# A change to a kernel

A Trainium2 kernel in raw Bass. Each change is traced through the code before it is run; then its result is given, and at the end why.

## The inputs

From the reference program:

~~~python
kernel_name = 'mk_conv_seq_d2_conv_nchw512_r2_a267be'
~~~

The reference program's inputs, by name, type and shape:

~~~text
x: float32 [8, 256, 32, 32]
L0_conv_gamma: float32 [256]
L0_conv_beta: float32 [256]
L0_conv_w_qkv: float32 [768, 256]
L0_conv_b_qkv: float32 [768]
L0_conv_w_proj: float32 [256, 256]
L0_conv_b_proj: float32 [256]
L1_conv_gn_w: float32 [256]
L1_conv_gn_b: float32 [256]
L1_conv_qkv_w: float32 [768, 256]
L1_conv_proj_w: float32 [256, 256]
L1_conv_proj_b: float32 [256]
~~~

## The kernel

This version passes the check below. Parts that the changes do not touch are left out, as marked.

~~~python
from contextlib import ExitStack
import numpy as np
import concourse.bass as bass
from concourse import mybir
F32 = mybir.dt.float32
F32R = mybir.dt.float32r
ALU = mybir.AluOpType
ACT = mybir.ActivationFunctionType
AX = mybir.AxisListType
LAYERS, B, C, S = 2, 8, 256, 1024
HEADS, GROUPS = 8, 32
EPS = 1e-5
HD = C // HEADS
SCALE = float(HD) ** -0.5
P = 128
CT = C // P
HG = HEADS // CT
NT = S // P
HALF = 512
NH = S // HALF
BLOCKS = LAYERS * B
SLOTS = BLOCKS * CT
UNITS = NH * NT * HG
KROWS = 3 * HD
MROW = KROWS
POOLED = 7
ADDS = POOLED - 1
POOLED_LAST = 4
QUARTERS = 2 * NH
STAGE_DMAS = 2 * 3
MAX_BANKS = 3
MAX_GROUP = HG * NH
LEAD = 4
AHEAD = NT * HG + LEAD
LATER = 1
PV_AT = 3
DENSE_AT = 1
SUMS_AT = 10
ROW_AT = 7
DIVIDE_AT = (1, 2, 2, 3)
BREAK_AT = 36
STATS_AT = (23, 26, 28, 33)
GN_AT = 51
NORMALISE_AT = (13, 17, 25, 29)
LOOP_FROM, LOOP_SLOTS = 1, 4
LOOPS = (SLOTS - 4) // LOOP_SLOTS
class Slot:
    def __init__(self, n, j, phase):
        self.n, self.j = n, j
        self.g = phase % 2
        self.qk = phase % 2
        self.v = (phase // 2) % 2
        self.phase = phase
def plain(n):
    return Slot(n, n // 2, n % 4)
def looped(i, k):
    return Slot(LOOP_SLOTS * i + LOOP_FROM + k, 2 * i + (LOOP_FROM + k) // 2, (LOOP_FROM + k) % 4)
def run_slots(eng, slot):
    slot(plain(0), first=True)
    with eng.Fori(0, LOOPS) as i:
        for k in range(LOOP_SLOTS):
            slot(looped(i, k))
    for n in range(LOOP_FROM + LOOPS * LOOP_SLOTS, SLOTS):
        slot(plain(n), has_next=n + 1 < SLOTS, has_second=n + 2 < SLOTS, has_third=n + 3 < SLOTS)
def max_unit_at(n, u):
    w = AHEAD + u
    return (n, w) if w < UNITS else (n + 1, w - UNITS)
def max_row_at(n, u):
    e = (AHEAD + u - ROW_AT) // MAX_GROUP
    return (n, e) if e < NT else (n + 1, e - NT)
def max_bank(u):
    if u < BREAK_AT:
        return u % MAX_BANKS
    return 1 if u == BREAK_AT else (u - 1) % MAX_BANKS
def attention_layers(nc, x, w_qkv, w_proj, pars, bias_v, bias_proj, ident_in, group_in, out):
    nc.disable_value_cache = True
    ctx = ExitStack()
    with ctx:
        def sb(name, shape, dt=F32):
            return ctx.enter_context(nc.sbuf_tensor(name, shape, dt))
        def bank(name):
            return ctx.enter_context(nc.psum_tensor(name, [P, HALF], F32))
        def sem(name):
            return ctx.enter_context(nc.semaphore(name))
        between = nc.dram_tensor("between", [B, CT, P, S], F32).ap()
# ... lines 86 to 90 left out
        ident = sb("ident", [P, P])
# ... lines 92 to 107 left out
        stage = {w: sb("stage_" + w, [P, S], F32R) for w in ("qh", "ql", "kh", "kl")}
        qs = [sb(f"qs{b}", [P, HG, S], F32R) for b in range(2)]
        ks = [sb(f"ks{b}", [P, HG, S], F32R) for b in range(2)]
        v = [sb(f"v{b}", [P, NT, C]) for b in range(2)]
        pt = [sb(f"pt{b}", [P, HG, HALF]) for b in range(4)]
        acc = [sb(f"acc{b}", [P, HG, HALF]) for b in range(NH)]
        raw_max = sb("raw_max", [P, 2, NT // NH, NH])
        neg_max = sb("neg_max", [P, 2, NT // NH])
        raw = sb("raw", [P, HALF])
        turned = sb("turned", [P, HALF])
        rden = sb("rden", [P, HALF // HD])
        att = sb("att", [P, CT, S])
        res = sb("res", [P, CT * NH, HALF])
# ... lines 121 to 124 left out
        ps_a = bank("ps_a")
# ... lines 126 to 130 left out
        stored = sem("stored")
        staged = [sem(f"staged_head{h}") for h in range(HG)]
# ... lines 133 to 143 left out
        qkl_done = sem("qkl_done")
# ... lines 145 to 147 left out
        proj_done = sem("proj_done")
        sm_ready = sem("sm_ready")
        max_done = sem("max_done")
        neg_done = sem("neg_done")
        mrow_ready = sem("mrow_ready")
        mrow_done = sem("mrow_done")
        st_ready = sem("st_ready")
        exp_done = sem("exp_done")
        pv_done = sem("pv_done")
# ... lines 157 to 164 left out
        def _(sp):
            def load_block(layer, src, image, parity):
                for ct in range(CT):
                    sp.dma_start(xn[parity][:, ct, :], src[image, ct]).then_inc(x_loaded, 16)
                sp.dma_start(par[:, parity, :], pars[layer]).then_inc(x_loaded, 16)
            def load_weights(layer):
                sp.dma_start(wq[:, :, :], w_qkv[layer]).then_inc(weights, 16)
                sp.dma_start(bv[:, :], bias_v[layer]).then_inc(weights, 16)
            def load_residual(layer, src, image):
                for ct in range(CT):
                    sp.dma_start(res[:, NH * ct:NH * ct + NH, :],
                                 src[image, ct].rearrange("p (h s) -> p h s", h=NH)).then_inc(res_loaded, 16)
                sp.dma_start(bp[:, :], bias_proj[layer]).then_inc(res_loaded, 16)
            def store_block(dst, j, image):
                for piece in range(CT * NH):
                    sp.wait_ge(proj_done, CT * NH * j + piece + 1)
                    h, ct = piece // CT, piece % CT
                    sp.dma_start(dst[image, ct][:, h * HALF:(h + 1) * HALF],
                                 res[:, NH * ct + h, :]).then_inc(stored, 16)
            def stage_slot(n, b):
                sp.wait_ge(qkl_done, 4 * n + 4)
                for h in range(HG):
                    for dst, parts in ((ks[b], ("kh", "kl", "kh")), (qs[b], ("qh", "qh", "ql"))):
                        for r, part in enumerate(parts):
                            sp.dma_start(dst[HD * r:HD * (r + 1), h, :].bitcast(F32),
                                         stage[part][HD * h:HD * (h + 1), :].bitcast(F32)).then_inc(staged[h], 16)
            load_block(0, x, 0, 0)
            sp.dma_start(group[:, :], group_in).then_inc(loaded, 16)
            sp.dma_start(ident[:, :], ident_in).then_inc(loaded, 16)
            load_weights(0)
            sp.wait_ge(x_loaded, 48)
            load_block(0, x, 1, 1)
            sp.dma_start(wp[:, :, :], w_proj[0]).then_inc(wproj_loaded, 16)
            stage_slot(0, 0)
            stage_slot(1, 1)
            def body(i, next_layer, done_layer):
                nsrc = x if next_layer == 0 else between
                dsrc, ddst = (x, between) if done_layer == 0 else (between, out)
                for k in range(LOOP_SLOTS):
                    s = looped(i, k)
                    if isinstance(i, int) and s.n == 2 * B - 2:
                        sp.wait_ge(qk_ready, 4 * 2 * B)
                        sp.wait_ge(v_done, 4 * B)
                        load_weights(1)
                        sp.wait_ge(weights, 64)
                    if s.g == 1:
                        sp.wait_ge(qkl_done, 4 * (2 * s.j + 2))
                        load_block(next_layer, nsrc, s.j + 2 - B * next_layer, s.v)
                    sp.wait_ge(st_ready, UNITS * s.n)
                    stage_slot(s.n + 1, 1 - s.qk)
                    if s.g == 1:
                        if not (isinstance(s.j, int) and s.j == 0):
                            sp.wait_ge(stored, 16 * CT * NH * s.j)
                        load_residual(done_layer, dsrc, s.j - B * done_layer)
                        continue
                    store_block(ddst, s.j - 1, s.j - 1 - B * done_layer)
                    if isinstance(i, int) and s.j == B:
                        sp.dma_start(wp[:, :, :], w_proj[1]).then_inc(wproj_loaded, 16)
                        sp.wait_ge(wproj_loaded, 32)
            turn = B // 2 - 1
            body(0, 0, 0)
# ... lines 226 to 228 left out
            with sp.Fori(turn + 1, LOOPS) as i:
                body(i, 1, 1)
            for n in range(LOOP_FROM + LOOPS * LOOP_SLOTS, SLOTS):
                s = plain(n)
                if n + 1 < SLOTS:
                    sp.wait_ge(st_ready, UNITS * n)
                    stage_slot(n + 1, 1 - s.qk)
                if s.g == 1:
                    sp.wait_ge(stored, 16 * CT * NH * s.j)
                    load_residual(1, between, s.j - B)
                else:
                    store_block(out, s.j - 1, s.j - 1 - B)
            store_block(out, BLOCKS - 1, B - 1)
            sp.wait_ge(stored, 16 * CT * NH * BLOCKS)
        @block.tensor
        def _(pe):
            def aux_free(mrows, sums, stats_done=None):
                if not (isinstance(mrows, int) and mrows == 0):
                    pe.wait_ge(mrow_done, mrows)
                if not (isinstance(sums, int) and sums == 0):
                    pe.wait_ge(norm_done, sums)
                if stats_done is not None:
                    pe.wait_ge(gm_done, stats_done)
            def scores_t(s, u):
                hf, t, h = u // (NT * HG), u // HG % NT, u % HG
                if not (isinstance(s.n, int) and UNITS * s.n + u < 2):
                    pe.wait_ge(exp_done, UNITS * s.n + u - 1)
                if t == 0:
                    pe.wait_ge(mrow_done, NT * s.n + HG * hf + h + 1)
                pe.matmul(ps_t[u % 2][:, :], ks[s.qk][0:KROWS + 1, h, t * P:(t + 1) * P],
                          qs[s.qk][0:KROWS + 1, h, hf * HALF:(hf + 1) * HALF],
                          start=True, stop=True).then_inc(st_ready, 1)
            def scores_for_max(slot_n, slot_qk, u):
                n, w = max_unit_at(slot_n, u)
                b = slot_qk if w >= AHEAD else 1 - slot_qk
                hf, h, t, kf = w // (NT * HG), w // MAX_GROUP % HG, w // NH % (NT // NH), w % NH
                if w % MAX_GROUP == 0 and hf == 0:
                    pe.wait_ge(staged[h], 16 * STAGE_DMAS * (n + 1))
                back = next(k for k in range(1, UNITS) if max_bank((u - k) % UNITS) == max_bank(u))
                if not isinstance(n, int) or UNITS * n + w >= back:
                    pe.wait_ge(max_done, UNITS * n + w - back + 1)
                c = hf * HALF + t * P
                pe.matmul(ps_m[max_bank(u)][:, :], qs[b][0:KROWS, h, c:c + P],
                          ks[b][0:KROWS, h, kf * HALF:(kf + 1) * HALF],
                          start=True, stop=True).then_inc(sm_ready, 1)
            def max_rows(n, e, sums, stats_done=None):
                pe.wait_ge(neg_done, NT * n + e + 1)
                aux_free(NT * n + e, sums, stats_done)
                for t in range(NT // NH):
                    mm = pe.matmul(ps_a[MROW:MROW + 1, t * P:(t + 1) * P], neg_max[:, e % 2, t:t + 1],
                                   ident[:, :], start=True, stop=True)
                mm.then_inc(mrow_ready, 1)
            def weighted_values(s, hf, t):
                half = NH * s.n + hf
                pe.wait_ge(exp_done, HG * (NT * half + t + 1))
                if t == 0:
                    if not (isinstance(half, int) and half == 0):
                        pe.wait_ge(raw_done, half)
                    if hf == 0:
                        pe.wait_ge(v_done, 4 * s.j + 4)
                for h in range(HG):
                    c = (s.g * HG + h) * HD
                    mm = pe.matmul(ps_v[HD * h:HD * (h + 1), :], v[s.v][:, t, c:c + HD],
                                   pt[t % 4][:, h, :], start=(t == 0), stop=(t == NT - 1))
                mm.then_inc(pv_done, 1)
            def sums(s, hf, mrows, pooled=POOLED):
                half = NH * s.n + hf
                pe.wait_ge(pool_added, ADDS * half + pooled - 1)
                aux_free(mrows, half)
                tiles = [pt[t % 4] for t in range(pooled, NT)] + [acc[hf]]
                for k, tile in enumerate(tiles):
                    for h in range(HG):
                        mm = pe.matmul(ps_a[HD * h:HD * (h + 1), :], ones[:, :], tile[:, h, :],
                                       start=(k == 0), stop=(k == len(tiles) - 1))
                mm.then_inc(sum_ready, 1)
            def project_qk(g, parity, r, kt, bank=ps_d):
                which, hf = r // NH, r % NH
                c = which * C + g * P
                mm = pe.matmul(bank[:, :], wq[:, kt, c:c + P], xn[parity][:, kt, hf * HALF:(hf + 1) * HALF],
                               start=(kt == 0), stop=(kt == CT - 1))
                if kt == CT - 1:
                    mm.then_inc(qk_ready, 1)
            def project_v(parity, r, t, bank=ps_d):
                for kt in range(CT):
                    mm = pe.matmul(bank[:, t * C:(t + 1) * C], xn[parity][:, kt, (2 * r + t) * P:(2 * r + t + 1) * P],
                                   wq[:, kt, 2 * C:3 * C], start=(kt == 0), stop=(kt == CT - 1))
                if t == 1:
                    mm.then_inc(v_ready, 1)
            def project_out(piece, kt):
                hf, ct = piece // CT, piece % CT
                mm = pe.matmul(ps_d[:, :], wp[:, kt, ct * P:(ct + 1) * P],
                               att[:, kt, hf * HALF:(hf + 1) * HALF], start=(kt == 0), stop=(kt == CT - 1))
                if kt == CT - 1:
                    mm.then_inc(proj_ready, 1)
            def group_stats(j, mrows, nsums):
                pe.wait_ge(mv_summed, j + 1)
                aux_free(mrows, nsums)
                mm = pe.matmul(ps_a[:, 0:2 * CT], group[:, :], channel_mv[:, :, :], start=True, stop=True)
                mm.then_inc(gm_ready, 1)
            def dense(s, u, first, has_next, has_second):
                step = u // HG
                r, part = step // 2 % 4, step % 2
                if step < UNITS // HG // 2:
                    if s.g == 0 and not first:
                        if part == 0:
                            if r == 0:
                                pe.wait_ge(qkl_done, 4 * (s.n + 1) + 4)
                            else:
                                pe.wait_ge(proj_done, 4 * (s.j - 1) + r)
                            pe.wait_ge(norm_done, NH * s.n - 1 + r // CT)
                        project_out(r, part)
                    if s.g == 1 and has_second:
                        if part == 0:
                            if r == 0:
                                pe.wait_ge(qkl_done, 4 * (s.n + 1) + 4)
                            else:
                                pe.wait_ge(v_done, 4 * (s.j + 1) + r)
                        project_v(1 - s.v, r, part)
                elif has_second:
                    if part == 0:
                        if r:
                            pe.wait_ge(qkl_done, 4 * (s.n + 2) + r)
                        elif s.g == 1:
                            pe.wait_ge(v_done, 4 * (s.j + 1) + 4)
                        else:
                            pe.wait_ge(xn_done, CT * NH * (s.j + 2))
                            if not first:
                                pe.wait_ge(proj_done, 4 * s.j)
                    project_qk(s.g, 1 - s.v, r, part)
                elif not has_next and step >= LAST_OUT:
                    piece, part = (step - LAST_OUT) // 2, (step - LAST_OUT) % 2
                    if part == 0:
                        pe.wait_ge(proj_done, 4 * s.j + piece)
                        pe.wait_ge(norm_done, NH * s.n + 1)
                    project_out(piece, part)
            def slot(s, first=False, has_next=True, has_second=True, has_third=True):
                prev = None if first else Slot(s.n - 1, s.j - (1 - s.g), (s.phase + 3) % 4)
                sums_before = NH * s.n - (not first)
                rows_before = NT * s.n + HG
                stats_done = None
                for u in range(UNITS):
                    scores_t(s, u)
                    if u % HG == DENSE_AT:
                        dense(s, u, first, has_next, has_second)
                    if has_next or AHEAD + u < UNITS:
                        scores_for_max(s.n, s.qk, u)
                    if u == SUMS_AT and not first:
                        sums(prev, NH - 1, rows_before)
                        sums_before = sums_before + 1
                    if u == SUMS_AT + UNITS // NH:
                        sums(s, 0, rows_before)
                        sums_before = sums_before + 1
                    if u % HG == PV_AT:
                        done = u // HG - 1
                        if done >= 0:
                            weighted_values(s, done // NT, done % NT)
                        elif not first:
                            weighted_values(prev, NH - 1, NT - 1)
                    if u % MAX_GROUP == ROW_AT and (has_next or max_row_at(0, u)[0] == 0):
                        max_rows(*max_row_at(s.n, u), sums_before, stats_done)
                        rows_before, stats_done = rows_before + 1, None
                    if s.g == 1 and has_third and u == GN_AT:
                        group_stats(s.j + 2, rows_before, sums_before)
                        stats_done = s.j + 3
            pe.wait_ge(loaded, 32)
            group_stats(0, 0, 0)
            pe.wait_ge(weights, 32)
            pe.wait_ge(wproj_loaded, 16)
            pe.wait_ge(xn_done, CT * NH)
# ... lines 398 to 400 left out
            for r in range(4):
                pe.wait_ge(qkl_done, r + 1)
                for t in range(2):
                    project_v(0, r, t, start_banks[r])
            group_stats(1, 0, 0)
            pe.wait_ge(v_done, 4)
            pe.wait_ge(ones_row_set, 2)
            for w in range(AHEAD):
                scores_for_max(-1, 1, w - AHEAD + UNITS)
                if w % MAX_GROUP == 0 and w // MAX_GROUP < 4:
                    r = w // MAX_GROUP
                    if r:
                        pe.wait_ge(qkl_done, 4 + r)
                    for kt in range(CT):
                        project_qk(1, 0, r, kt)
                if w % MAX_GROUP == 3 and w > MAX_GROUP:
                    max_rows(0, w // MAX_GROUP - 1, 0, 2)
            run_slots(pe, slot)
            last = plain(SLOTS - 1)
            weighted_values(last, NH - 1, NT - 1)
            sums(last, NH - 1, NT * SLOTS, POOLED_LAST)
            for piece in range(CT, CT * NH):
                pe.wait_ge(proj_done, 4 * (BLOCKS - 1) + piece)
                if piece == CT:
                    pe.wait_ge(norm_done, NH * SLOTS)
                for kt in range(CT):
                    project_out(piece, kt)
        @block.scalar
        def _(act):
            def exp(s, u):
# ... lines 431 to 433 left out
                if h == 0 and started:
                    act.wait_ge(pv_done, NT * half + t - 3)
                    if t >= 4:
                        act.wait_ge(pool_added, ADDS * half + max(1, t - 4))
                    elif t + 4 < POOLED:
                        act.wait_ge(pool_added, ADDS * (half - 1) + t + 4)
                    else:
                        act.wait_ge(sum_ready, half)
                act.wait_ge(st_ready, UNITS * s.n + u + 1)
                act.activation(pt[t % 4][:, h, :], ps_t[u % 2][:, :], ACT.Exp, scale=SCALE).then_inc(exp_done, 1)
            def max_row(n, b, e):
                hf, h = e // HG, e % HG
                act.wait_ge(mrow_ready, NT * n + e + 1)
                act.activation(qs[b][MROW:MROW + 1, h, hf * HALF:(hf + 1) * HALF], ps_a[MROW:MROW + 1, :],
                               ACT.Identity).then_inc(mrow_done, 1)
            def values_out(half):
                act.wait_ge(pv_done, NT * half + NT)
                if not (isinstance(half, int) and half == 0):
                    act.wait_ge(norm_done, half)
                act.activation(raw[:, :], ps_v[:, :], ACT.Identity).then_inc(raw_done, 1)
            def qk_high(n, g, parity, r, bank=ps_d):
                which, hf = r // NH, r % NH
                if r == 0 and not (isinstance(n, int) and n == 0):
                    for h in range(HG):
                        act.wait_ge(staged[h], 16 * STAGE_DMAS * n)
                act.wait_ge(qk_ready, 4 * n + r + 1)
                dst = stage["qh" if which == 0 else "kh"]
                act.activation(dst[:, hf * HALF:(hf + 1) * HALF], bank[:, :], ACT.Identity,
                               bias=par[:, parity, 4 + 2 * which + g:5 + 2 * which + g]).then_inc(qkh_done, 1)
            def group_stats_out(j):
                act.wait_ge(gm_ready, j + 1)
                act.activation(gm[:, :, :], ps_a[:, 0:2 * CT].rearrange("p (c k) -> p c k", c=CT),
                               ACT.Identity).then_inc(gm_done, 1)
            def normalise(j, parity, part):
                ct, cols = part // NH, slice(part % NH * HALF, (part % NH + 1) * HALF)
                act.wait_ge(gn_step, GN_STEPS * (j + 1))
                act.activation(xn[parity][:, ct, cols], xn[parity][:, ct, cols], ACT.Identity,
                               scale=gn_a[:, ct:ct + 1], bias=gn_c[:, ct:ct + 1]).then_inc(xn_done, 1)
            def slot(s, first=False, has_next=True, has_second=True, has_third=True):
                for u in range(UNITS):
                    exp(s, u)
                    if u == PV_AT + LATER and not first:
                        values_out(NH * s.n - 1)
                    if u == PV_AT + LATER + UNITS // NH:
                        values_out(NH * s.n)
                    if u % MAX_GROUP == ROW_AT and (has_next or max_row_at(0, u)[0] == 0):
                        n, e = max_row_at(s.n, u)
                        max_row(n, s.qk if e >= HG else 1 - s.qk, e)
                    if s.g == 1 and has_third and u == GN_AT + LATER:
                        group_stats_out(s.j + 2)
                    if s.g == 0 and has_second and not first and u in NORMALISE_AT:
                        normalise(s.j + 1, 1 - s.v, NORMALISE_AT.index(u))
                    if has_second and u >= UNITS // 2 and u % (2 * HG) == DENSE_AT + HG + LATER:
                        qk_high(s.n + 2, s.g, 1 - s.v, (u - UNITS // 2) // (2 * HG))
# ... lines 488 to 494 left out
                normalise(1, 1, part)
            for r in range(4):
                qk_high(1, 1, 0, r)
                if r:
                    max_row(0, 0, r - 1)
            max_row(0, 0, HG - 1)
            run_slots(act, slot)
            values_out(NH * SLOTS - 1)
        @block.vector
        def _(dve):
            def max_unit(slot_n, u):
                n, w = max_unit_at(slot_n, u)
                e, t, kf = w // MAX_GROUP, w // NH % (NT // NH), w % NH
                dve.wait_ge(sm_ready, UNITS * n + w + 1)
                if w % MAX_GROUP == 0 and not (isinstance(n, int) and NT * n + e < 2):
                    dve.wait_ge(neg_done, NT * n + e - 1)
                dve.tensor_reduce(raw_max[:, e % 2, t, kf:kf + 1], ps_m[max_bank(u)][:, :], AX.X, ALU.max)\
                   .then_inc(max_done, 1)
                if w % MAX_GROUP == MAX_GROUP - 1:
                    dve.wait_ge(max_done, UNITS * n + w + 1)
                    if not (isinstance(n, int) and NT * n + e < 2):
                        dve.wait_ge(mrow_ready, NT * n + e - 1)
                    dve.tensor_reduce(neg_max[:, e % 2, :], raw_max[:, e % 2, :, :], AX.X, ALU.max,
                                      negate=True).then_inc(neg_done, 1)
            def qk_low(n, g, parity, r, bank=ps_d):
                which, hf = r // NH, r % NH
                cols = slice(hf * HALF, (hf + 1) * HALF)
                hi, lo = (stage["qh"], stage["ql"]) if which == 0 else (stage["kh"], stage["kl"])
                dve.wait_ge(qkh_done, 4 * n + r + 1)
                dve.scalar_tensor_tensor(out=lo[:, cols], in0=bank[:, :],
                                         scalar=par[:, parity, 4 + 2 * which + g:5 + 2 * which + g],
                                         in1=hi[:, cols].bitcast(F32), op0=ALU.add,
                                         op1=ALU.subtract).then_inc(qkl_done, 1)
            def v_out(j, parity, r, bank=ps_d):
                dve.wait_ge(v_ready, 4 * j + r + 1)
                dve.tensor_tensor(v[parity][:, 2 * r:2 * r + 2, :], bank[:, :].rearrange("p (t c) -> p t c", t=2),
                                  bv[:, :].rearrange("p (t c) -> p t c", t=2), ALU.add).then_inc(v_done, 1)
            def channel_stats(j, parity, part):
                ct, hf = part // NH, part % NH
                if part == 0:
                    dve.wait_ge(x_loaded, 48 * (j + 1))
                dve.bn_stats(stats[:, ct, hf, :], xn[parity][:, ct, hf * HALF:(hf + 1) * HALF]).then_inc(bn_done, 1)
            def add_quarters(j):
                dve.wait_ge(mv_done, MV_STEPS * (j + 1))
                dve.tensor_reduce(channel_mv[:, :, :], mv[:, :, :, :].rearrange("p c q k -> p c k q"),
                                  AX.X, ALU.add).then_inc(mv_summed, 1)
            def divide(half, g, hf, step):
                if step == 0:
                    dve.wait_ge(sum_ready, half + 1)
                    dve.transpose(turned[:, :], ps_a[:, :]).then_inc(divide_step, 1)
                elif step == 1:
                    dve.wait_ge(divide_step, 3 * half + 1)
                    dve.reciprocal(rden[:, :], turned[:, 0:HALF:HD]).then_inc(divide_step, 1)
                elif step == 2:
                    dve.wait_ge(divide_step, 3 * half + 2)
                    dve.transpose(ps_a[:, :], rden[:, :].unsqueeze(2).to_broadcast([P, HALF // HD, HD]))\
                       .then_inc(divide_step, 1)
                else:
                    dve.wait_ge(raw_done, half + 1)
                    dve.wait_ge(divide_step, 3 * half + 3)
                    dve.tensor_tensor(att[:, g, hf * HALF:(hf + 1) * HALF], raw[:, :], ps_a[:, :],
                                      ALU.mult).then_inc(norm_done, 1)
            def project_out(j, piece):
                hf, ct = piece // CT, piece % CT
                if piece == 0:
                    dve.wait_ge(res_loaded, 48 * (j + 1))
                dve.wait_ge(proj_ready, 4 * j + piece + 1)
                r = res[:, NH * ct + hf, :]
                dve.scalar_tensor_tensor(out=r, in0=ps_d[:, :], scalar=bp[:, ct:ct + 1], in1=r,
                                         op0=ALU.add, op1=ALU.add).then_inc(proj_done, 1)
            def slot(s, first=False, has_next=True, has_second=True, has_third=True):
                for u in range(UNITS):
                    if u % (2 * HG) == DENSE_AT + HG + LATER:
                        r = u // (2 * HG) % 4
                        if u < UNITS // 2 and s.g == 0 and not first:
                            project_out(s.j - 1, r)
                        if u < UNITS // 2 and s.g == 1 and has_second:
                            v_out(s.j + 1, 1 - s.v, r)
                        if not has_next and (u - LATER) // HG > LAST_OUT:
                            project_out(s.j, ((u - LATER) // HG - LAST_OUT) // 2)
                    if has_second and u >= UNITS // 2 and u % (2 * HG) == DENSE_AT + HG + 2 * LATER:
                        qk_low(s.n + 2, s.g, 1 - s.v, (u - UNITS // 2) // (2 * HG))
                    if has_next or AHEAD + u < UNITS:
                        max_unit(s.n, u)
                    for step, at in enumerate(DIVIDE_AT):
                        if u == SUMS_AT + at and not first:
                            divide(NH * s.n - 1, 1 - s.g, NH - 1, step)
                        if u == SUMS_AT + UNITS // NH + at:
                            if s.g == 0 and not first and step == len(DIVIDE_AT) - 1:
                                dve.wait_ge(proj_ready, 4 * s.j)
                            divide(NH * s.n, s.g, 0, step)
                    if s.g == 1 and has_third and u in STATS_AT:
                        channel_stats(s.j + 2, s.v, STATS_AT.index(u))
                    if s.g == 1 and has_third and u == GN_AT - 1:
                        add_quarters(s.j + 2)
# ... lines 590 to 592 left out
            for r in range(4):
                qk_low(0, 0, 0, r, start_banks[r])
            dve.wait_ge(weights, 32)
            for r in range(4):
                v_out(0, 0, r, start_banks[r])
# ... lines 598 to 610 left out
        def _(pool):
            def mean_square(j):
                pool.wait_ge(bn_done, CT * NH * (j + 1))
                parts = stats[:, :, :, :].rearrange("p c h (o k) -> p c (h o) k", o=2)
                mean, m2 = parts[:, :, :, 1], parts[:, :, :, 2]
                pool.tensor_tensor(sq4[:, :, :], mean, mean, ALU.mult).then_inc(mv_done, 1)
                pool.tensor_tensor(mv[:, :, :, 1], m2, inv_count[:, :, :], ALU.mult).then_inc(mv_done, 1)
                pool.tensor_copy(mv[:, :, :, 0], mean).then_inc(mv_done, 1)
                pool.wait_ge(mv_done, MV_STEPS * j + 3)
                pool.tensor_tensor(mv[:, :, :, 1], mv[:, :, :, 1], sq4[:, :, :], ALU.add).then_inc(mv_done, 1)
            def scale_and_shift(j, parity):
                pool.wait_ge(gm_done, j + 1)
                step = [0]
                def then(ins):
                    ins.then_inc(gn_step, 1)
                    step[0] += 1
                    pool.wait_ge(gn_step, GN_STEPS * j + step[0])
                then(pool.tensor_tensor(sq[:, :], gm[:, :, 0], gm[:, :, 0], ALU.mult))
                then(pool.tensor_tensor(var[:, :], gm[:, :, 1], sq[:, :], ALU.subtract))
                then(pool.tensor_tensor(var[:, :], var[:, :], eps[:, :], ALU.add))
                then(pool.tensor_tensor(rstd[:, :], var[:, :], neg_half[:, :], ALU.pow))
                then(pool.tensor_tensor(gn_a[:, :], rstd[:, :], par[:, parity, 0:2], ALU.mult))
                then(pool.tensor_tensor(sq[:, :], gm[:, :, 0], gn_a[:, :], ALU.mult))
                then(pool.tensor_tensor(gn_c[:, :], par[:, parity, 2:4], sq[:, :], ALU.subtract))
            def add(half, hf, t):
                pool.wait_ge(exp_done, HG * (NT * half + t + 1))
                if t == 1:
                    if not (isinstance(half, int) and half < NH):
                        pool.wait_ge(sum_ready, half - 1)
                    a = pt[0]
                else:
                    pool.wait_ge(pool_added, ADDS * half + t - 1)
                    a = acc[hf]
                pool.tensor_tensor(acc[hf][:, :, :], a[:, :, :], pt[t % 4][:, :, :], ALU.add).then_inc(pool_added, 1)
            def slot(s, first=False, has_next=True, has_second=True, has_third=True):
                for hf in range(NH):
                    for t in range(1, POOLED if has_next or hf < NH - 1 else POOLED_LAST):
                        add(NH * s.n + hf, hf, t)
                        if s.g == 1 and has_third and hf == 1 and t == 1:
                            mean_square(s.j + 2)
                        if s.g == 1 and has_third and hf == 1 and t == 4:
                            scale_and_shift(s.j + 2, s.v)
            for tile, value in ((ones, 1.0), (neg_half, -0.5), (eps, EPS)):
                pool.memset(tile[:, :], value).then_inc(constants_set, 1)
            pool.memset(inv_count[:, :, :], QUARTERS / S).then_inc(constants_set, 1)
            pool.wait_ge(constants_set, 4)
            mean_square(0)
            scale_and_shift(0, 0)
            for b in range(2):
                pool.memset(ks[b][MROW:MROW + 1, :, :].bitcast(F32), 1.0).then_inc(ones_row_set, 1)
                pool.wait_ge(ones_row_set, b + 1)
            mean_square(1)
            scale_and_shift(1, 1)
            run_slots(pool, slot)
MV_STEPS = 4
GN_STEPS = 7
LAST_OUT = 12
_OUT = (B, C, 32, 32)
def kernel(x, L0_conv_gamma, L0_conv_beta, L0_conv_w_qkv, L0_conv_b_qkv, L0_conv_w_proj, L0_conv_b_proj,
# ... lines 670 to 672 left out
    def tiles(a):
        return np.ascontiguousarray(a.reshape(CT, P, -1).transpose(1, 0, 2))
    def qkv(w):
        return tiles(w.reshape(HEADS, 3, HD, C).transpose(3, 1, 0, 2).reshape(C, 3 * C))
    def columns(a):
        return a.reshape(CT, P).T
# ... lines 679 to 682 left out
    arrays = {
# ... lines 684 to 688 left out
        "bias_v_dram": np.stack([np.ascontiguousarray(np.broadcast_to(np.tile(bias[2], HALF // C), (P, HALF)))
# ... lines 690 to 696 left out
    args = [nc.dram_tensor(name, a.shape, F32, kind="ExternalInput").ap() for name, a in arrays.items()]
    out = nc.dram_tensor("out_dram", [B, CT, P, S], F32, kind="ExternalOutput").ap()
# ... lines 699 to 702 left out
~~~

## The check

Each version is built for the chip and then run in the instruction-level simulator with its race detector on. The run must end, and the outputs must be finite and agree with the reference within bounds. A version can fail by a data race, a semaphore race, a deadlock, NaN or inf, wrong values, a read of memory that it has not written, or a refusal by the build. The simulator fills memory that was never written with NaN and refuses most reads of bytes that still belong to an earlier tile. The race detector takes semaphore waits and drains, with what follows from them, as order. Queue order serves between TensorE's matmuls and transposes, except in the row-tile case below; on another engine it does not order a compute instruction's write after an earlier compute instruction's read, whatever the distance. It also counts as data races, when nothing orders them, two engines on one PSUM bank and 32-partition quadrant, reads included; two matmuls from different row tiles of one tiling mode into one bank and quadrant; and two Pool instructions in which different Q7 cores both read or both write the same 16 partitions, the cores being counted from each operand's start partition. A wait on an engine's compute instruction covers its earlier compute instructions. Most reads of SBUF or PSUM bytes last written under another tensor's name are refused, padding included.

## Change 1, to the kernel above

~~~diff
--- before.py
+++ after.py
@@ -28,6 +28,7 @@
 POOLED_LAST = 4
 QUARTERS = 2 * NH
 STAGE_DMAS = 2 * 3
+ROW_DMAS = 16 * (NT // NH)
 MAX_BANKS = 3
 MAX_GROUP = HG * NH
 LEAD = 4
@@ -36,7 +37,7 @@
 PV_AT = 3
 DENSE_AT = 1
 SUMS_AT = 10
-ROW_AT = 7
+ROWS_AT = 3
 DIVIDE_AT = (1, 2, 2, 3)
 BREAK_AT = 36
 STATS_AT = (23, 26, 28, 33)
@@ -65,9 +66,9 @@
 def max_unit_at(n, u):
     w = AHEAD + u
     return (n, w) if w < UNITS else (n + 1, w - UNITS)
-def max_row_at(n, u):
-    e = (AHEAD + u - ROW_AT) // MAX_GROUP
-    return (n, e) if e < NT else (n + 1, e - NT)
+def row_at(slot_n, u):
+    e = (AHEAD + u) // MAX_GROUP
+    return NT * slot_n + e
 def max_bank(u):
     if u < BREAK_AT:
         return u % MAX_BANKS
@@ -112,7 +113,7 @@
         pt = [sb(f"pt{b}", [P, HG, HALF]) for b in range(4)]
         acc = [sb(f"acc{b}", [P, HG, HALF]) for b in range(NH)]
         raw_max = sb("raw_max", [P, 2, NT // NH, NH])
-        neg_max = sb("neg_max", [P, 2, NT // NH])
+        neg_max = sb("neg_max", [P, HG, NT // NH], F32R)
         raw = sb("raw", [P, HALF])
         turned = sb("turned", [P, HALF])
         rden = sb("rden", [P, HALF // HD])
@@ -149,8 +150,7 @@
         sm_ready = sem("sm_ready")
         max_done = sem("max_done")
         neg_done = sem("neg_done")
-        mrow_ready = sem("mrow_ready")
-        mrow_done = sem("mrow_done")
+        row_loaded = [sem(f"row_loaded_head{h}") for h in range(HG)]
         st_ready = sem("st_ready")
         exp_done = sem("exp_done")
         pv_done = sem("pv_done")
@@ -175,19 +175,31 @@
                     sp.dma_start(res[:, NH * ct:NH * ct + NH, :],
                                  src[image, ct].rearrange("p (h s) -> p h s", h=NH)).then_inc(res_loaded, 16)
                 sp.dma_start(bp[:, :], bias_proj[layer]).then_inc(res_loaded, 16)
-            def store_block(dst, j, image):
-                for piece in range(CT * NH):
-                    sp.wait_ge(proj_done, CT * NH * j + piece + 1)
-                    h, ct = piece // CT, piece % CT
-                    sp.dma_start(dst[image, ct][:, h * HALF:(h + 1) * HALF],
-                                 res[:, NH * ct + h, :]).then_inc(stored, 16)
-            def stage_slot(n, b):
-                sp.wait_ge(qkl_done, 4 * n + 4)
-                for h in range(HG):
-                    for dst, parts in ((ks[b], ("kh", "kl", "kh")), (qs[b], ("qh", "qh", "ql"))):
-                        for r, part in enumerate(parts):
-                            sp.dma_start(dst[HD * r:HD * (r + 1), h, :].bitcast(F32),
-                                         stage[part][HD * h:HD * (h + 1), :].bitcast(F32)).then_inc(staged[h], 16)
+            def store_piece(dst, j, image, piece):
+                sp.wait_ge(proj_done, CT * NH * j + piece + 1)
+                h, ct = piece // CT, piece % CT
+                sp.dma_start(dst[image, ct][:, h * HALF:(h + 1) * HALF],
+                             res[:, NH * ct + h, :]).then_inc(stored, 16)
+            def stage_head(n, b, h):
+                if h == 0:
+                    sp.wait_ge(qkl_done, 4 * n + 4)
+                for dst, parts in ((ks[b], ("kh", "kl", "kh")), (qs[b], ("qh", "qh", "ql"))):
+                    for r, part in enumerate(parts):
+                        sp.dma_start(dst[HD * r:HD * (r + 1), h, :].bitcast(F32),
+                                     stage[part][HD * h:HD * (h + 1), :].bitcast(F32)).then_inc(staged[h], 16)
+            def load_row(row, b, e):
+                hf, h = e // HG, e % HG
+                sp.wait_ge(neg_done, row + 1)
+                for t in range(NT // NH):
+                    c = hf * HALF + t * P
+                    sp.dma_start(qs[b][MROW:MROW + 1, h, c:c + P].bitcast(F32), neg_max[:, h, t:t + 1].bitcast(F32),
+                                 allow_slow_non_contiguous=True).then_inc(row_loaded[h], 16)
+            def slot_row(s, u, has_next=True):
+                e = row_at(0, u)
+                if e < NT:
+                    load_row(row_at(s.n, u), s.qk, e)
+                elif has_next:
+                    load_row(row_at(s.n, u), 1 - s.qk, e - NT)
             load_block(0, x, 0, 0)
             sp.dma_start(group[:, :], group_in).then_inc(loaded, 16)
             sp.dma_start(ident[:, :], ident_in).then_inc(loaded, 16)
@@ -195,10 +207,33 @@
             sp.wait_ge(x_loaded, 48)
             load_block(0, x, 1, 1)
             sp.dma_start(wp[:, :, :], w_proj[0]).then_inc(wproj_loaded, 16)
-            stage_slot(0, 0)
-            stage_slot(1, 1)
+            for h in range(HG):
+                stage_head(0, 0, h)
+            for e in range(HG - 1):
+                load_row(e, 0, e)
+            for h in range(HG):
+                stage_head(1, 1, h)
+            load_row(HG - 1, 0, HG - 1)
+            for u in range(ROWS_AT, UNITS, MAX_GROUP):
+                slot_row(plain(0), u)
+            def slot(s, next_layer=None, dsrc=None, ddst=None, done_layer=None, has_next=True):
+                if has_next:
+                    sp.wait_ge(st_ready, UNITS * s.n)
+                for u in range(0, UNITS, MAX_GROUP):
+                    if has_next and u < HG * MAX_GROUP:
+                        stage_head(s.n + 1, 1 - s.qk, u // MAX_GROUP)
+                    slot_row(s, u + ROWS_AT, has_next)
+                    piece = u // MAX_GROUP
+                    if s.g == 1 and piece == 0 and next_layer is not None:
+                        sp.wait_ge(qkl_done, 4 * (2 * s.j + 2))
+                        load_block(next_layer, x if next_layer == 0 else between, s.j + 2 - B * next_layer, s.v)
+                    if s.g == 1 and piece == 1:
+                        if not (isinstance(s.j, int) and s.j == 0):
+                            sp.wait_ge(stored, 16 * CT * NH * s.j)
+                        load_residual(done_layer, dsrc, s.j - B * done_layer)
+                    if s.g == 0 and piece < CT * NH:
+                        store_piece(ddst, s.j - 1, s.j - 1 - B * done_layer, piece)
             def body(i, next_layer, done_layer):
-                nsrc = x if next_layer == 0 else between
                 dsrc, ddst = (x, between) if done_layer == 0 else (between, out)
                 for k in range(LOOP_SLOTS):
                     s = looped(i, k)
@@ -207,18 +242,8 @@
                         sp.wait_ge(v_done, 4 * B)
                         load_weights(1)
                         sp.wait_ge(weights, 64)
-                    if s.g == 1:
-                        sp.wait_ge(qkl_done, 4 * (2 * s.j + 2))
-                        load_block(next_layer, nsrc, s.j + 2 - B * next_layer, s.v)
-                    sp.wait_ge(st_ready, UNITS * s.n)
-                    stage_slot(s.n + 1, 1 - s.qk)
-                    if s.g == 1:
-                        if not (isinstance(s.j, int) and s.j == 0):
-                            sp.wait_ge(stored, 16 * CT * NH * s.j)
-                        load_residual(done_layer, dsrc, s.j - B * done_layer)
-                        continue
-                    store_block(ddst, s.j - 1, s.j - 1 - B * done_layer)
-                    if isinstance(i, int) and s.j == B:
+                    slot(s, next_layer, dsrc, ddst, done_layer)
+                    if isinstance(i, int) and s.g == 0 and s.j == B:
                         sp.dma_start(wp[:, :, :], w_proj[1]).then_inc(wproj_loaded, 16)
                         sp.wait_ge(wproj_loaded, 32)
             turn = B // 2 - 1
@@ -229,22 +254,13 @@
             with sp.Fori(turn + 1, LOOPS) as i:
                 body(i, 1, 1)
             for n in range(LOOP_FROM + LOOPS * LOOP_SLOTS, SLOTS):
-                s = plain(n)
-                if n + 1 < SLOTS:
-                    sp.wait_ge(st_ready, UNITS * n)
-                    stage_slot(n + 1, 1 - s.qk)
-                if s.g == 1:
-                    sp.wait_ge(stored, 16 * CT * NH * s.j)
-                    load_residual(1, between, s.j - B)
-                else:
-                    store_block(out, s.j - 1, s.j - 1 - B)
-            store_block(out, BLOCKS - 1, B - 1)
+                slot(plain(n), None, between, out, 1, n + 1 < SLOTS)
+            for piece in range(CT * NH):
+                store_piece(out, BLOCKS - 1, B - 1, piece)
             sp.wait_ge(stored, 16 * CT * NH * BLOCKS)
         @block.tensor
         def _(pe):
-            def aux_free(mrows, sums, stats_done=None):
-                if not (isinstance(mrows, int) and mrows == 0):
-                    pe.wait_ge(mrow_done, mrows)
+            def aux_free(sums, stats_done=None):
                 if not (isinstance(sums, int) and sums == 0):
                     pe.wait_ge(norm_done, sums)
                 if stats_done is not None:
@@ -254,7 +270,7 @@
                 if not (isinstance(s.n, int) and UNITS * s.n + u < 2):
                     pe.wait_ge(exp_done, UNITS * s.n + u - 1)
                 if t == 0:
-                    pe.wait_ge(mrow_done, NT * s.n + HG * hf + h + 1)
+                    pe.wait_ge(row_loaded[h], ROW_DMAS * (NH * s.n + hf + 1))
                 pe.matmul(ps_t[u % 2][:, :], ks[s.qk][0:KROWS + 1, h, t * P:(t + 1) * P],
                           qs[s.qk][0:KROWS + 1, h, hf * HALF:(hf + 1) * HALF],
                           start=True, stop=True).then_inc(st_ready, 1)
@@ -271,13 +287,6 @@
                 pe.matmul(ps_m[max_bank(u)][:, :], qs[b][0:KROWS, h, c:c + P],
                           ks[b][0:KROWS, h, kf * HALF:(kf + 1) * HALF],
                           start=True, stop=True).then_inc(sm_ready, 1)
-            def max_rows(n, e, sums, stats_done=None):
-                pe.wait_ge(neg_done, NT * n + e + 1)
-                aux_free(NT * n + e, sums, stats_done)
-                for t in range(NT // NH):
-                    mm = pe.matmul(ps_a[MROW:MROW + 1, t * P:(t + 1) * P], neg_max[:, e % 2, t:t + 1],
-                                   ident[:, :], start=True, stop=True)
-                mm.then_inc(mrow_ready, 1)
             def weighted_values(s, hf, t):
                 half = NH * s.n + hf
                 pe.wait_ge(exp_done, HG * (NT * half + t + 1))
@@ -291,10 +300,10 @@
                     mm = pe.matmul(ps_v[HD * h:HD * (h + 1), :], v[s.v][:, t, c:c + HD],
                                    pt[t % 4][:, h, :], start=(t == 0), stop=(t == NT - 1))
                 mm.then_inc(pv_done, 1)
-            def sums(s, hf, mrows, pooled=POOLED):
+            def sums(s, hf, stats_done=None, pooled=POOLED):
                 half = NH * s.n + hf
                 pe.wait_ge(pool_added, ADDS * half + pooled - 1)
-                aux_free(mrows, half)
+                aux_free(half, stats_done)
                 tiles = [pt[t % 4] for t in range(pooled, NT)] + [acc[hf]]
                 for k, tile in enumerate(tiles):
                     for h in range(HG):
@@ -320,9 +329,9 @@
                                att[:, kt, hf * HALF:(hf + 1) * HALF], start=(kt == 0), stop=(kt == CT - 1))
                 if kt == CT - 1:
                     mm.then_inc(proj_ready, 1)
-            def group_stats(j, mrows, nsums):
+            def group_stats(j, nsums):
                 pe.wait_ge(mv_summed, j + 1)
-                aux_free(mrows, nsums)
+                aux_free(nsums)
                 mm = pe.matmul(ps_a[:, 0:2 * CT], group[:, :], channel_mv[:, :, :], start=True, stop=True)
                 mm.then_inc(gm_ready, 1)
             def dense(s, u, first, has_next, has_second):
@@ -364,8 +373,7 @@
             def slot(s, first=False, has_next=True, has_second=True, has_third=True):
                 prev = None if first else Slot(s.n - 1, s.j - (1 - s.g), (s.phase + 3) % 4)
                 sums_before = NH * s.n - (not first)
-                rows_before = NT * s.n + HG
-                stats_done = None
+                stats_done = s.j + 2 if s.g == 0 and not first and has_third else None
                 for u in range(UNITS):
                     scores_t(s, u)
                     if u % HG == DENSE_AT:
@@ -373,10 +381,10 @@
                     if has_next or AHEAD + u < UNITS:
                         scores_for_max(s.n, s.qk, u)
                     if u == SUMS_AT and not first:
-                        sums(prev, NH - 1, rows_before)
+                        sums(prev, NH - 1, stats_done)
                         sums_before = sums_before + 1
                     if u == SUMS_AT + UNITS // NH:
-                        sums(s, 0, rows_before)
+                        sums(s, 0)
                         sums_before = sums_before + 1
                     if u % HG == PV_AT:
                         done = u // HG - 1
@@ -384,14 +392,10 @@
                             weighted_values(s, done // NT, done % NT)
                         elif not first:
                             weighted_values(prev, NH - 1, NT - 1)
-                    if u % MAX_GROUP == ROW_AT and (has_next or max_row_at(0, u)[0] == 0):
-                        max_rows(*max_row_at(s.n, u), sums_before, stats_done)
-                        rows_before, stats_done = rows_before + 1, None
                     if s.g == 1 and has_third and u == GN_AT:
-                        group_stats(s.j + 2, rows_before, sums_before)
-                        stats_done = s.j + 3
+                        group_stats(s.j + 2, sums_before)
             pe.wait_ge(loaded, 32)
-            group_stats(0, 0, 0)
+            group_stats(0, 0)
             pe.wait_ge(weights, 32)
             pe.wait_ge(wproj_loaded, 16)
             pe.wait_ge(xn_done, CT * NH)
@@ -402,7 +406,7 @@
                 pe.wait_ge(qkl_done, r + 1)
                 for t in range(2):
                     project_v(0, r, t, start_banks[r])
-            group_stats(1, 0, 0)
+            group_stats(1, 0)
             pe.wait_ge(v_done, 4)
             pe.wait_ge(ones_row_set, 2)
             for w in range(AHEAD):
@@ -413,12 +417,10 @@
                         pe.wait_ge(qkl_done, 4 + r)
                     for kt in range(CT):
                         project_qk(1, 0, r, kt)
-                if w % MAX_GROUP == 3 and w > MAX_GROUP:
-                    max_rows(0, w // MAX_GROUP - 1, 0, 2)
             run_slots(pe, slot)
             last = plain(SLOTS - 1)
             weighted_values(last, NH - 1, NT - 1)
-            sums(last, NH - 1, NT * SLOTS, POOLED_LAST)
+            sums(last, NH - 1, None, POOLED_LAST)
             for piece in range(CT, CT * NH):
                 pe.wait_ge(proj_done, 4 * (BLOCKS - 1) + piece)
                 if piece == CT:
@@ -441,11 +443,6 @@
                         act.wait_ge(sum_ready, half)
                 act.wait_ge(st_ready, UNITS * s.n + u + 1)
                 act.activation(pt[t % 4][:, h, :], ps_t[u % 2][:, :], ACT.Exp, scale=SCALE).then_inc(exp_done, 1)
-            def max_row(n, b, e):
-                hf, h = e // HG, e % HG
-                act.wait_ge(mrow_ready, NT * n + e + 1)
-                act.activation(qs[b][MROW:MROW + 1, h, hf * HALF:(hf + 1) * HALF], ps_a[MROW:MROW + 1, :],
-                               ACT.Identity).then_inc(mrow_done, 1)
             def values_out(half):
                 act.wait_ge(pv_done, NT * half + NT)
                 if not (isinstance(half, int) and half == 0):
@@ -476,9 +473,6 @@
                         values_out(NH * s.n - 1)
                     if u == PV_AT + LATER + UNITS // NH:
                         values_out(NH * s.n)
-                    if u % MAX_GROUP == ROW_AT and (has_next or max_row_at(0, u)[0] == 0):
-                        n, e = max_row_at(s.n, u)
-                        max_row(n, s.qk if e >= HG else 1 - s.qk, e)
                     if s.g == 1 and has_third and u == GN_AT + LATER:
                         group_stats_out(s.j + 2)
                     if s.g == 0 and has_second and not first and u in NORMALISE_AT:
@@ -495,9 +489,6 @@
                 normalise(1, 1, part)
             for r in range(4):
                 qk_high(1, 1, 0, r)
-                if r:
-                    max_row(0, 0, r - 1)
-            max_row(0, 0, HG - 1)
             run_slots(act, slot)
             values_out(NH * SLOTS - 1)
         @block.vector
@@ -512,9 +503,9 @@
                    .then_inc(max_done, 1)
                 if w % MAX_GROUP == MAX_GROUP - 1:
                     dve.wait_ge(max_done, UNITS * n + w + 1)
-                    if not (isinstance(n, int) and NT * n + e < 2):
-                        dve.wait_ge(mrow_ready, NT * n + e - 1)
-                    dve.tensor_reduce(neg_max[:, e % 2, :], raw_max[:, e % 2, :, :], AX.X, ALU.max,
+                    if not (isinstance(n, int) and NT * n + e < HG):
+                        dve.wait_ge(row_loaded[e % HG], ROW_DMAS * (NH * n + e // HG))
+                    dve.tensor_reduce(neg_max[:, e % HG, :], raw_max[:, e % 2, :, :], AX.X, ALU.max,
                                       negate=True).then_inc(neg_done, 1)
             def qk_low(n, g, parity, r, bank=ps_d):
                 which, hf = r // NH, r % NH
~~~

### Trace

1. The hunks in order.
- Constants: `ROW_DMAS = 16 * (NT // NH)` = 64. `ROW_AT` becomes `ROWS_AT = 3`, and `row_at` gives a global row.
- `neg_max` goes from [P,2,4] F32 to [P,HG,4] F32R.
- Semaphores `mrow_ready` and `mrow_done` go; four `row_loaded` semaphores come.
- SP: `stage_slot` splits into `stage_head`, `store_block` into `store_piece`, and `load_row`, `slot_row` and `slot` are added.
- SP prologue, body and tail are rewritten.
- PE: `max_rows` is removed, `aux_free` loses its row wait, `scores_t` waits on `row_loaded`, and `stats_done` moves to `sums`.
- ACT: `max_row` is removed.
- DVE: the `neg_max` reuse wait and index change.

2. Numbers. HG=4, NT=8, NH=2, UNITS=64, MAX_GROUP=8, AHEAD=36, SLOTS=32. Row e has `hf, h = e // HG, e % HG`. In a slot, u=3,11,19,27 give (36+u)//8 = 4,5,6,7, and u=35,43,51,59 give 8 to 11, which are rows 0 to 3 of the next slot, sent to `1 - s.qk`. Row 4 ends at w=39, u=3; row 8 ends at u=35. These are the points where DVE raises `neg_done`. In slot 31 `has_next` is false, so only rows 4 to 7 are loaded, matching DVE's `AHEAD + u < UNITS`.

3. Are the bytes correct? Source `neg_max[:, h, t:t+1]` is 128 partitions by one element; the destination is partition 96, columns c to c+127, with c = hf*512 + t*128. `scores_for_max` places queries c to c+127 on the output partitions, so element p goes to column c+p. Four values of t fill the half. The write starts at one partition and the source partitions are in dim 0, as the Trainium skill's DMA page requires. Slowest non-size-1 dims are 128 and 128. Element counts agree, though shapes are [1,128] against [128,1]; whether the builder demands equal shapes is not shown. The slow-pattern flag is given.

4. Is F32R legal from DVE? `tensor_reduce` with ALU.max writes it; `qk_low` already writes F32R from DVE. A max does not accumulate rounding. The dtype means the DMA copies bytes already written as F32R, as staging does, and the shift cancels between numerator and denominator. A builder objection to this reduction is possible but no printed line shows one.

5. Read-after-write on the row. `scores_t` at t=0 waits `row_loaded[h]` for 64*(2n+hf+1). Slot 0, hf=0: 64, row h. Slot 0, hf=1: 128, row 4+h. Slot 31, hf=1: 4096, the 64th row of that head. Counts agree.

6. Can the increments of two rows of one head mix, which the skill's DMA page warns of? Row r+4 is issued after `neg_done` r+5. DVE raises that only after `row_loaded[e % HG]` reaches 64*(2n+e//4), which is all earlier rows of that head landed. For row 4 this is 64, for row 8 128, for row 12 (n=1, e=4) 192. Rows 0 to 3 skip it, being first uses. So one row per head is in flight, and the same wait protects `neg_max` from being overwritten while a DMA reads it.

7. Overwriting qs row 96. Next-slot rows go to `qs[1-qk]`, read last by slot n-1; SP waited `st_ready` 64n at the slot's start. Rows 4 to 7 go to `qs[qk]`, last read by slot n-2. In slot 31 the wait is absent, but slot 30's 64*30 covers slot 29, the previous user. Slot 0 has no earlier reader. Current hf=0 scores read columns 0..511 while rows 4 to 7 write 512..1023. Closed. Rows 0:96 are restaged after the same wait, which also covers the earlier max matmuls of slot n-1.

8. Deadlock in the prologue? SP waits `qkl_done` 4, stages slot 0, and then waits for rows 0 to 2. Row 2 needs w=23. PE's max matmuls need only staged slot 0 and `max_done`, and its interleaved projections need `qkl_done` 4+r; ACT's `qk_high(1,...)` waits only staged slot 0. Then `stage_head(1,1,0)` waits `qkl_done` 8, whose last projection is at w=24. DVE's interleaving there is partly left out, but its removed-wait path needs no row load before row 4. Row 3 then precedes PE's u=3.

9. Deadlock in a middle slot, n=2 (g=0)? SP: stage head 0, row 4 (u=3), store piece 0 (DVE u=6), stage 1, row 5 (u=11), piece 1 (u=14), stage 2, row 6 (u=19), piece 2 (u=22), stage 3, row 7 (u=27), piece 3 (u=30), row 8 (u=35). PE needs staged heads at u=28,36,44,52 and rows 4 to 7 at u=32..35: each issued before. DVE's row 8 at u=35 needs row 4 landed. No circle.

10. A g=1 slot: `load_block` after row 4 needs `qkl_done` for slots up to n, weaker than the stage wait just met; DVE wants x at u=23. `load_residual` waits `stored` 64j, all issued in the preceding slot. Slot 14 waits `qk_ready` 64 and `v_done` 32, both reached in slot 13; the weights then land before slot 15 is staged, which PE awaits at u=28 before reading them at u=33. The `wp` load keeps its place after the last block of layer 0, with `s.g == 0` replacing the `continue`.

11. Bank ps_a after the lost row waits. `group_stats` at u=51 waits `norm_done` 2n+1, all halves whose sums were issued. Its ACT read must finish before the next PE write, `sums(prev, ...)` at u=10 of the g=0 slot: `stats_done = s.j + 2`. From slot 1, group_stats(2) needs `gm_done` 3; slot 2 has j=1, giving 3. Slot 28: 16, the last. Slot 30 has no third and slot 29 made no stats. Correct.

12. The prologue's `max_rows(0, ..., 0, 2)` waited `gm_done` 2; that is gone. Does slot 0's `sums(s, 0)` at u=42, with no wait for half 0, race ACT's read of group_stats(1)? PE has waited `exp_done` through u=42, and those exps follow ACT's prologue normalise(1), which follows that read through `gn_step` and `gm_done`. A wait covers the engine's earlier instructions, so it closes.

13. Other orders once carried by `mrow_done`: ps_t keeps `exp_done`, ps_v `raw_done`, ps_d `qkl_done`; att keeps DVE's `proj_ready`; channel_mv is covered by later `sm_ready`. No user of the deleted semaphores remains in the printed code.

14. Forecast: no data fault is found. The riskiest access is the four-DMA row write into qs partition 96, closed by the `row_loaded` waits in PE and DVE. The remaining doubt is a builder rule on the [128,1] to [1,128] copy or the F32R reduction. A pass is expected.

Verdict before the run: it passes the check (chance of passing: 80 in 100).

### Result

The version passed the check. It also gave the right result on a Trainium2 chip.

## Why change 1 passed

A near version failed with a data race:

~~~text
RaceCondition: Single-core race (core 0)
WRITE(qs0) without proper synchronization with prior op WRITE(qs0) that updates row_loaded_head3 to 16, but this WRITE only waited on row_loaded_head3 >= 0. Both are SDMA packets (numbered per (queue, engine) ring, over the whole run, in the order their producers registered them): prior is packets on HWDGE queue of SP (qSPDynamicHW) engines 0,1,2,3,4,5,6,7,8,9,10,11,12,13,14,15 (#71 on engine 0); current is packets on HWDGE queue of SP (qSPDynamicHW) engines 0,1,2,3,4,5,6,7,8,9,10,11,12,13,14,15 (#75 on engine 0): same ring (engine 0), but no packet from #71 up to (not including) #75 carries D [cut]
[cut]
~~~

From that version to this one:

~~~diff
--- before.py
+++ after.py
@@ -68,5 +68,5 @@
     return (n, w) if w < UNITS else (n + 1, w - UNITS)
 def row_at(slot_n, u):
-    e = (AHEAD + u - ROWS_AT) // MAX_GROUP - 1
+    e = (AHEAD + u) // MAX_GROUP
     return NT * slot_n + e
 def max_bank(u):
~~~

The near version broke at the handover from the SP prologue to the slots. The prologue loads rows 0 to 3 once, the last by `load_row(HG - 1, 0, HG - 1)`, and then calls `slot_row(plain(0), u)` from `u = 3`. With `e = (AHEAD + u) // MAX_GROUP`, that is 39 // 8 = 4, so the first slot row is row 4.

The near version had `(AHEAD + u - ROWS_AT) // MAX_GROUP - 1` = 36 // 8 - 1 = 3. Row 3 was therefore loaded twice: the same `qs[0]`, head 3, columns and semaphore. Its `neg_done` wait had already passed, so nothing waited for the first copy. That fits the message: two writes of `qs0`, `row_loaded_head3` at 16 against a wait of 0, and packets #71 and #75, four row DMAs apart. Likely they are the two copies of `t = 0`.

The rule comes from the message and the Trainium skill's DMA page: one ring does not order two DMAs' writes of the same bytes. In the passing version, `load_row` waits `neg_done` for row + 1, and DVE raises it for the next row of a head only after `row_loaded[e % HG]` has its full 64-step count. The duplicate would also have put head 3's count 64 ahead, letting `scores_t` pass early (not run on a chip).

The trace in hindsight. The forecast was right. Step 2 decided it, with rows 4 to 7 starting at u=3, together with step 6; the last step named the row write but not the prologue handover.

Step 8, "waits only staged slot 0", is false: `qk_high` also waits `qk_ready`. Step 10, "all issued in the preceding slot", is false: 64j counts j blocks, and the preceding slot issues only block j-1's four pieces. Step 12, "PE has waited `exp_done` through u=42", is false: the wait there is `exp_done` >= 41, exps 0 to 40. None changes the outcome.

Steps 8, 10 and 12 rested partly on left-out lines. The pass settles the builder doubts about the [128,1] to [1,128] copy and the F32R reduction.

To carry over. When row loads are split between a prologue and a loop, compute the loop's first index by hand and check that it follows the prologue's last, since a row loaded twice, with nothing waiting for the first copy, races with itself and shifts its semaphore count.
